# A change to a kernel

A Trainium2 kernel in raw Bass. Each change is traced through the code before it is run; then its result is given, and at the end why.

## The inputs

From the reference program:

~~~python
kernel_name = 'mk_conv_seq_d4_conv_nhwc96_r2_2deded'
~~~

The reference program's inputs, by name, type and shape:

~~~text
x: float32 [8, 64, 64, 48]
L0_conv_w_qkv: float32 [48, 144]
L0_conv_b_qkv: float32 [144]
L0_conv_w_ln: float32 [48, 48]
L0_conv_b_ln: float32 [48]
L0_conv_bn_gamma: float32 [48]
L0_conv_bn_beta: float32 [48]
L0_conv_bn_mean: float32 [48]
L0_conv_bn_var: float32 [48]
L0_conv_w1: float32 [1, 1, 96, 96]
L0_conv_b1: float32 [96]
L0_conv_w2: float32 [3, 3, 96, 96]
L0_conv_b2: float32 [96]
L0_conv_w3: float32 [1, 1, 96, 48]
L0_conv_b3: float32 [48]
L1_conv_dw_kernel: float32 [3, 3, 1, 48]
L1_conv_dw_bias: float32 [48]
L1_conv_pw_kernel: float32 [1, 1, 48, 48]
L1_conv_pw_bias: float32 [48]
L1_conv_gamma: float32 [48]
L1_conv_beta: float32 [48]
L1_conv_moving_mean: float32 [48]
L1_conv_moving_var: float32 [48]
L2_conv_Wr: float32 [48, 4]
L2_conv_br: float32 [4]
L2_conv_Wpw: float32 [4, 48, 192]
L2_conv_bpw: float32 [4, 192]
L2_conv_Wdw: float32 [4, 3, 3, 192]
L2_conv_bdw: float32 [4, 192]
L2_conv_Wpwl: float32 [4, 192, 48]
L2_conv_bpwl: float32 [4, 48]
L2_conv_g1: float32 [192]
L2_conv_b1: float32 [192]
L2_conv_m1: float32 [192]
L2_conv_v1: float32 [192]
L2_conv_g2: float32 [192]
L2_conv_b2: float32 [192]
L2_conv_m2: float32 [192]
L2_conv_v2: float32 [192]
L2_conv_g3: float32 [48]
L2_conv_b3: float32 [48]
L2_conv_m3: float32 [48]
L2_conv_v3: float32 [48]
L3_conv_dw_kernel: float32 [3, 3, 1, 48]
L3_conv_dw_bias: float32 [48]
L3_conv_pw_kernel: float32 [1, 1, 48, 48]
L3_conv_pw_bias: float32 [48]
L3_conv_gamma: float32 [48]
L3_conv_beta: float32 [48]
L3_conv_moving_mean: float32 [48]
L3_conv_moving_var: float32 [48]
~~~

## The kernel

This version passes the check below. Parts that the changes do not touch are left out, as marked.

~~~python
from contextlib import ExitStack
import concourse.bass as bass
from concourse import mybir
F32 = mybir.dt.float32
F32R = mybir.dt.float32r
ALU = mybir.AluOpType
ACT = mybir.ActivationFunctionType
AX = mybir.AxisListType
IMAGES, H, W, C = 8, 64, 64, 48
C2 = 2 * C
TOKENS = H * W
PAIRS = H // 2
# ... lines 13 to 15 left out
EXPERTS = 4
M = 192
M1 = 128
M2 = M - M1
TAPS = 9
WP = W + 2
BANK = 512
CHUNKS = TOKENS // BANK
PCHUNKS = HALF // BANK
ROWS = BANK // W
X_AT, ONE_AT, K_AT, TOK = 0, C, C + 1, 2 * C + 1
ODD_AT = 64
P2 = ODD_AT + C
SUMS = 2 * C + 1
# ... lines 30 to 42 left out
E_BOTTOM, E_OTHER, E_ALL = M1, M1 + M2, M1 + 3 * M2
# ... lines 44 to 51 left out
class Ring:
    def __init__(self, banks, readers, first_free=False):
        assert len(readers) % 2 == 0
        self.banks, self.readers, self.first_free = banks, readers, first_free
    def bank(self, k):
        return self.banks[k % 2]
    def take(self, pe, image, k):
        sem, each, nth = self.readers[k - 2]
        if k >= 2:
            pe.wait_ge(sem, image * each + nth)
        elif not self.first_free and (not isinstance(image, int) or image > 0):
            pe.wait_ge(sem, image * each)
        return self.banks[k % 2]
# ... lines 65 to 68 left out
        self.engine, self.image, self.k = engine, image, 0
# ... lines 70 to 75 left out
def columns(ap, offset, dims):
    return bass.AP(ap.tensor, ap.offset + offset, [list(ap.ap[0])] + [list(d) for d in dims])
# ... lines 78 to 80 left out
def conv_chain_kernel(nc, a, out):
    ctx = ExitStack()
    with ctx:
        def sb(name, shape, dt=F32):
            return ctx.enter_context(nc.sbuf_tensor(name, shape, dt))
# ... lines 86 to 88 left out
            return a[name].rearrange("(o n) -> o n", o=1)
        col0 = sb("col0", [P2, Z_ROWS])
        b2c = sb("b2c", [C2, 1])
# ... lines 92 to 98 stand in the diff
        inv0 = sb("inv0", [C + 1, 1])
        qk_mean = sb("qk_mean", [P2 + 1, 2])
        qkw = sb("qkw", [P2 + 1, C2])
        wva_aug = sb("wva_aug", [SUMS, C2])
        w1_q, w1_x = sb("w1_q", [P2, C2]), sb("w1_x", [P2 + 1, C2])
        w2_h, w2_l = sb("w2_h", [128, TAPS, C2], F32R), sb("w2_l", [128, TAPS, C2], F32R)
        w2_row = sb("w2_row", [C2, 3, C2], F32R)
        w3p = sb("w3p", [C2, ODD_AT])
# ... lines 107 to 113 stand in the diff
        s1, s2, u, r = (sb(n, [128, k, 2 * RUN]) for n, k in (("s1", 2), ("s2", 1), ("u", 2), ("r", 1)))
        twin = sb("twin", [P2, P2])
        rk = sb("rk", [P2, 1])
        gs = sb("gs", [P2, SUMS])
        msum, mean = sb("msum", [P2, PCHUNKS]), sb("mean", [P2, 1])
# ... lines 119 to 126 stand in the diff
        tok = sb("tok", [128, RUN, 2, TOK])
        q2 = sb("q2", [128, RUN, P2])
# ... lines 129 to 133 left out
        y1_parts = sb("y1_parts", [128, 2, H + 2, WP], F32R)
        y1_h, y1_h_again = (y1_parts[0:C2, part, :, :] for part in range(2))
        y2 = [t[0:C2, 0:2, :].rearrange("p a n -> p (a n)") for t in (xq, y1)]
        v = sb("v", [P2, 2, BANK])
# ... lines 138 to 144 stand in the diff
        dwa = sb("dwa", [128, H, W])
        dwb = sb("dwb", [128, PAIRS, W])
# ... lines 147 to 153 left out
        def scratch(partitions, width):
            at = scratch_used[0]
            scratch_used[0] += width
            assert scratch_used[0] <= (H + 2) * WP
            return h1a_flat[0:partitions, at:at + width]
        tab0, tab96, tab192 = scratch(Z_ROWS, C), scratch(T_ROWS, P2), scratch(U_ROWS, M)
# ... lines 160 to 163 left out
        norm3, norm1 = scratch(C, C), scratch(M1, M)
# ... lines 165 to 170 left out
        banks = [ctx.enter_context(nc.psum_tensor(f"bank{n}", [128, BANK], F32)) for n in range(8)]
# ... lines 172 to 174 left out
        cleared, masks_ready = sem("cleared"), sem("masks_ready")
# ... lines 176 to 179 left out
        rw_done, expand_done, project_done, l3_done, outt_done = (sem(n) for n in ("rw_done", "expand_done", "project_done", "l3_done", "outt_done"))
# ... lines 181 to 192 left out
        apart_copied, shifts_copied = ([sem(f"{n}_copied{p}") for p in range(PIECES)] for n in ("apart", "shifts"))
# ... lines 194 to 209 left out
        B_W3, B_L1, B_RW, B_HALO, B_E = 0, (4, 5, 6, 7), 8, 9, 10
        ring_b = Ring(banks[2:4], [(v_ready, PCHUNKS, n + 1) for n in range(PCHUNKS)]
# ... lines 212 to 279 left out
        def load(dst, src):
            loads.append((dst, src))
# ... lines 282 to 297 left out
        for n, names in norms.items():
            for r0, name in zip((T_VAR, T_GAMMA, T_MEAN, T_BETA), names):
                load(*both(tab96, r0 + n - L1, 1, row(name)))
        for r0, name in ((T_DWB1, "L1_conv_dw_bias"), (T_PWB1, "L1_conv_pw_bias"),
                         (T_DWB3, "L3_conv_dw_bias"), (T_PWB3, "L3_conv_pw_bias")):
            load(*both(tab96, r0, 1, row(name)))
        load(*both(tab96, T_BPWL, EXPERTS, a["L2_conv_bpwl"]))
        for r0, name in ((T_S1, "L1_conv_dw_kernel"), (T_S3, "L3_conv_dw_kernel")):
            dw = a[name].rearrange("h w o c -> h (w o) c")
            for g, (even, odd) in enumerate(((1, 2), (0, 1), (None, 0), (2, None))):
                for par, kh in enumerate((even, odd)):
                    if kh is not None:
                        load(tab96[r0 + 3 * g:r0 + 3 * g + 3, par * ODD_AT:par * ODD_AT + C], dw[kh])
# ... lines 311 to 324 stand in the diff
        for r0, name in ((U_VAR, "L2_conv_v1"), (U_VAR + 1, "L2_conv_v2"), (U_GAMMA, "L2_conv_g1"),
                         (U_GAMMA + 1, "L2_conv_g2"), (U_MEAN, "L2_conv_m1"), (U_MEAN + 1, "L2_conv_m2"),
                         (U_BETA, "L2_conv_b1"), (U_BETA + 1, "L2_conv_b2")):
            load(tab192[r0:r0 + 1, :], row(name))
        for r0, rows, src in ((U_BPW, EXPERTS, a["L2_conv_bpw"]), (U_BDW, EXPERTS, a["L2_conv_bdw"]),
                              (U_WDW, EXPERTS * TAPS, a["L2_conv_Wdw"].rearrange("e h w m -> (e h w) m"))):
            load(tab192[r0:r0 + rows, :], src)
# ... lines 332 to 334 left out
        def y1_view(tile, k):
            r0 = 1 + 2 * ROWS * (k // 2) + k % 2
            return tile[:, r0:r0 + 2 * ROWS - 1:2, 1:W + 1]
        def tokens(at):
            return columns(tok[:, :, :, :], at, [[2 * TOK, RUN], [TOK, 2], [1, C]])
        def queries():
            return columns(q2[:, :, :], 0, [[P2, RUN], [ODD_AT, 2], [1, C]])
        def by_token(tile, at):
            return tile[:, at, :].rearrange("p (i b) -> p i b", b=2)
        def each_channel(tile, at):
            return columns(tile[:, at, :], 0, [[2, RUN], [1, 2], [0, C]])
        def token(par, i, at, n):
            return tok[:, i, par, at:at + n]
        def after(engine, semaphore, value):
            if not isinstance(value, int) or value > 0:
                engine.wait_ge(semaphore, value)
# ... lines 351 to 357 stand in the diff
            for n, tile in enumerate(cleared_tiles):
                nc.vector.memset(tile[:], 0.0).then_inc(cleared, 1)
            steps = [0]
            def step(instruction, name=None):
                instruction.then_inc(prep_dve, 1)
                steps[0] += 1
                dve.wait_ge(prep_dve, steps[0])
                if name is not None:
                    marks[name] = steps[0]
# ... lines 367 to 370 left out
            step(nc.vector.memset(q2[:, :, C:ODD_AT], 1.0))
            step(nc.vector.memset(w1_x[:, :], 0.0))
            step(nc.vector.memset(xcm[C2:P2 + 1, :], 1.0))
            step(nc.vector.memset(ones[:], 1.0))
            def fold_norm(inv, shift, gamma, mean, beta):
                step(nc.vector.reciprocal(inv, inv))
                step(nc.vector.tensor_tensor(inv, inv, gamma, ALU.mult))
# ... lines 378 to 431 left out
                step(nc.vector.tensor_copy(colm[:, :, :], banks[6][:, 0:2 * 64].rearrange("p (c u) -> p c u", c=2)[:, :, 0:U_ROWS]), "columns")
                step(nc.vector.tensor_scalar_add(inv96[:, L1:], col96[:, T_VAR:T_VAR + 3], BN_EPS))
                step(nc.vector.tensor_scalar_add(invm[:, :, :], colm[:, :, U_VAR:U_VAR + 2], BN_EPS), "variances")
            def prepare_pairs():
# ... lines 436 to 439 left out
                step(nc.vector.tensor_scalar(norm1[0:M2, M1:M], ident[0:M2, 0:M2], invm[0:M2, 1, 0:1], None, ALU.mult))
                step(nc.vector.tensor_scalar(norm3[:, :], ident[0:C, 0:C], inv96[0:C, L2:L2 + 1], None, ALU.mult))
                dve.wait_ge(prep_pe, 12)
                for n, (layer, s0, pwb) in enumerate(((L1, T_S1, T_PWB1), (L3, T_S3, T_PWB3))):
                    step(nc.vector.scalar_tensor_tensor(out=conv_bias[:, n:n + 1], in0=banks[7][0:P2, 64 + n:65 + n],
                                                        scalar=col96[:, pwb:pwb + 1], in1=inv96[:, layer:layer + 1],
                                                        op0=ALU.add, op1=ALU.mult))
                    step(nc.vector.tensor_tensor(conv_bias[:, n:n + 1], conv_bias[:, n:n + 1], shift96[:, layer:layer + 1], ALU.add))
                    step(nc.vector.tensor_tensor(wt_f.rearrange("p (k g o) -> p k g o", k=3, g=4),
                                                 columns(col96[:, :], s0, [[1, 3], [3, 4], [0, C]]),
                                                 columns(pw[layer][:, :], 0, [[0, 3], [0, 4], [1, C]]), ALU.mult))
                    own, beside = (wt_f.rearrange("p (k b g o) -> p k b g o", k=3, b=2, g=2)[:, :, b, :, :] for b in range(2))
                    for src, parts in ((own, [t[layer][0:P2, :, :] for t in (wt_h, wt_l)]),
                                       (beside, [t[:, :, :].bitcast(F32R) for t in wt_beside[layer]])):
                        hi, lo = (columns(t, 0, [[P2, 3], [ODD_AT, 2], [1, C]]) for t in parts)
# ... lines 455 to 457 left out
            def prepare_experts():
                for tile in (pc, lin, lin_const):
# ... lines 460 to 468 stand in the diff
                step(nc.vector.memset(mask_half[:, :], 0.0))
                for half in range(2):
                    step(nc.vector.memset(mask_half[half * M2:(half + 1) * M2, half:half + 1], 1.0))
                for c in range(2):
                    w_in = colm[:, c, U_WDW:U_ROWS].rearrange("p (e t) -> p t e", e=EXPERTS)
                    step(nc.vector.tensor_scalar(lin[:, Y_DW + c * TAPS:Y_DW + (c + 1) * TAPS, :], w_in,
                                                 invm[:, c, 1:2], None, ALU.mult))
                    step(nc.vector.tensor_scalar(lin[:, Y_DWB + c, :], colm[:, c, U_BDW:U_BDW + EXPERTS], invm[:, c, 1:2], None, ALU.mult))
                    step(nc.vector.tensor_scalar(lin[:, Y_B1 + c, :], colm[:, c, U_BPW:U_BPW + EXPERTS], invm[:, c, 0:1], None, ALU.mult))
                    step(nc.vector.tensor_copy(lin_const[:, Y_DWB + c:Y_DWB + c + 1], shiftm[:, c, 1:2]))
                    step(nc.vector.tensor_copy(lin_const[:, Y_B1 + c:Y_B1 + c + 1], shiftm[:, c, 0:1]))
                step(nc.vector.tensor_scalar(lin[0:P2, Y_B3, :], col96[:, T_BPWL:T_BPWL + EXPERTS], inv96[:, L2:L2 + 1], None, ALU.mult))
                step(nc.vector.tensor_copy(lin_const[0:P2, Y_B3:Y_B3 + 1], shift96[:, L2:L2 + 1]))
                step(nc.vector.memset(h1a[:, 0:H + 2:H + 1, :], 0.0))
                step(nc.vector.memset(h1a[:, :, 0:WP:WP - 1], 0.0))
            def norms_begin(image):
                attn_chain.begin(dve, image)
                dve.wait_ge(squared, 16 * image + 16)
                attn_chain(nc.vector.tensor_reduce(by_token(s1, 1), tokens(K_AT), axis=AX.X, op=ALU.add))
# ... lines 488 to 490 left out
            def scale_k(image):
                dve.wait_ge(u_ready, 2 * image + 1)
                k = tokens(K_AT)
                nc.vector.tensor_tensor(k, k, each_channel(u, 1), ALU.mult).then_inc(k_scaled, 1)
# ... lines 495 to 507 left out
            def norms_end(image):
# ... lines 509 to 513 left out
                nc.vector.tensor_tensor(q, q, each_channel(r, 0), ALU.mult).then_inc(q_scaled, 1)
                attn2_chain.end()
            def sums_apart(image):
                bank = ring_a.bank(A_G)
                dve.wait_ge(g_done, 2 * image + 2)
                for at in (0, ODD_AT):
                    nc.vector.tensor_copy(gs[at:at + C, :], bank[at:at + C, 0:SUMS]).then_inc(gs_ready, 1)
            def sums_out(image):
# ... lines 522 to 525 left out
                nc.vector.tensor_tensor(gm[:, :], both_parities, gram_mask[:, :], ALU.mult).then_inc(gt_ready, 1)
# ... lines 527 to 530 left out
            def conv1_weights(image):
# ... lines 532 to 535 left out
                nc.vector.tensor_scalar(w1_q[:, :], bank[0:P2, 0:C2], rk[:, 0:1], None, ALU.mult).then_inc(w1_ready, 1)
# ... lines 537 to 541 left out
            def depthwise(image, s0, s1):
                for s in range(s0, s1):
# ... lines 544 to 552 left out
                    nc.vector.scalar_tensor_tensor(out=dst, in0=tap_input(n, t), scalar=weight,
                                                   in1=dst, op0=ALU.mult, op1=ALU.add).then_inc(tap_step, 1)
            def depthwise_last(chosen):
                for n, t in LAST_STEPS[chosen]:
# ... lines 557 to 560 left out
                    if t == 0:
                        nc.vector.tensor_scalar(dst, taps[0], weight, dyn_last[:, Y_DWB + c:Y_DWB + c + 1],
                                                ALU.mult, ALU.add).then_inc(tap_step, 1)
                    else:
                        if (n, t - 1) in LAST_STEPS:
                            dve.wait_ge(tap_step, last_value(n, t - 1))
                        nc.vector.scalar_tensor_tensor(out=dst, in0=taps[t], scalar=weight,
                                                       in1=dst, op0=ALU.mult, op1=ALU.add).then_inc(tap_step, 1)
            def halo_out(f):
                bank = ring_b.bank(B_HALO)
                dve.wait_ge(expand_done, 13 * f + 1)
                for n, (half, r) in enumerate(((slice(0, M2), PAIRS + 1), (slice(M2, M1), 0))):
                    nc.vector.tensor_scalar(h1b[half, r, 1:W + 1], bank[half, n * W:(n + 1) * W],
                                            dyn_of(f)[half, Y_B1 + 1:Y_B1 + 2], 0.0, ALU.add, ALU.max).then_inc(h1b_ready, 1)
            def h1b_rows(f, n):
                par, g = n % 2, n // 2
                r0 = 1 + 2 * ROWS * g + par
                dve.wait_ge(expand_done, 13 * f + n + 2)
                nc.vector.tensor_scalar(h1b[:, r0:r0 + 2 * ROWS - 1:2, 1:W + 1],
                                        ring_b.bank(B_E + n)[:, :].rearrange("p (j w) -> p j w", w=W),
                                        dyn_of(f)[:, Y_B1 + 1:Y_B1 + 2], 0.0, ALU.add, ALU.max).then_inc(h1b_ready, 1)
            def conv1_out(image, f):
                if image is not None:
                    after(dve, l3_done, PCHUNKS * (image - 1))
                    after(dve, x2_copied, 16 * X2_COPIES * image)
                    nc.vector.memset(y1_parts[APART:C2, 0, 1:H + 1, 0:WP:WP - 1].bitcast(F32), 0.0).then_inc(edge_cleared, 1)
# ... lines 587 to 601 left out
            def conv2_out(f, back):
                for k in range(CHUNKS):
# ... lines 604 to 612 left out
                    nc.vector.scalar_tensor_tensor(out=dst, in0=ring_c.bank(C_2 + k)[0:C2, :],
                                                   scalar=b2c[:, 0:1], in1=dst,
                                                   op0=ALU.add, op1=ALU.max).then_inc(y2_ready, 1)
# ... lines 616 to 619 left out
            def w3_out(f, m):
# ... lines 621 to 623 left out
                nc.vector.scalar_tensor_tensor(
                    out=v[:, m % 2, :], in0=ring_b.bank(B_W3 + m)[0:P2, :], scalar=col0[:, Z_B3:Z_B3 + 1],
                    in1=xcm[0:P2, m * BANK:(m + 1) * BANK], op0=ALU.add, op1=ALU.add).then_inc(v_ready, 1)
# ... lines 627 to 643 left out
            def mean_out(f):
                dve.wait_ge(x2_ready, PCHUNKS * f + PCHUNKS)
                nc.vector.tensor_reduce(mean[:, :], msum[:, :], axis=AX.X, op=ALU.add).then_inc(mean_sum, 1)
                dve.wait_ge(mean_sum, f + 1)
                nc.vector.scalar_tensor_tensor(out=mean_b[:, :], in0=ones[0:P2, :], scalar=mean[:, 0:1], in1=ones[0:P2, :],
                                               op0=ALU.mult, op1=ALU.mult).then_inc(mean_ready, 1)
            def route(f):
                dve.wait_ge(rw_done, f + 1)
                nc.vector.scalar_tensor_tensor(out=rwz[:, :], in0=ring_b.bank(B_RW)[:, 0:EXPERTS], scalar=1.0 / TOKENS, in1=br[:, :],
                                               op0=ALU.mult, op1=ALU.add).then_inc(rwz_ready, 1)
# ... lines 654 to 658 left out
            def mix_weights(f):
# ... lines 660 to 666 left out
                parts = ((slice(0, M1), slice(0, M1)), (slice(E_OTHER, E_OTHER + M2), slice(M1, M)))
# ... lines 668 to 683 left out
            def iteration(f, attn, back):
                conv2_out(f, back)
                if attn is not None:
                    nc.vector.memset(tok[:, :, :, ONE_AT], 1.0)
                    nc.vector.memset(q2[:, :, C:ODD_AT], 1.0).then_inc(one_placed, 1)
# ... lines 689 to 806 left out
        def wait(sp, semaphore, value):
            if not isinstance(value, int) or value > 0:
                sp.wait_ge(semaphore, value)
                sp.sem_inc(sync_waits, 1)
# ... lines 811 to 818 left out
        def load_xt(sp, image):
            src = x_rows(image)
            wait(sp, conv2_done, CHUNKS * image)
# ... lines 822 to 825 left out
        def copy_beside(sp, n, m):
# ... lines 827 to 830 left out
            own, dst = a_parts[n][:, :, :, :].bitcast(F32), b_parts.bitcast(F32)
# ... lines 832 to 841 left out
        def copy_thirds(sp, image):
            wait(sp, edge_cleared, image + 1)
            for p in range(PIECES):
                rows = slice(1 + p * H // PIECES, 1 + (p + 1) * H // PIECES)
                first, second = (y1_parts[:, part, rows, :].bitcast(F32).rearrange("p h w -> p (h w)") for part in range(2))
                low = y1_l[:, rows, :].bitcast(F32).rearrange("p h w -> p (h w)")
                wait(sp, y1h_ready, CHUNKS * image + 2 * p + 2)
                sp.dma_start(second[0:C2, :], first[0:C2, :]).then_inc(apart_copied[p], 16)
                wait(sp, y1l_ready, POOL_CHUNKS * image + min(2 * p + 2, POOL_CHUNKS))
                if p == PIECES - 1:
                    wait(sp, y1l_last, image + 1)
                    wait(sp, y1l_edges, (PIECES + 2) * (image + 1))
                sp.dma_start(first[C2:128, :], low[THIRD:2 * THIRD, :]).then_inc(apart_copied[p], 16)
                sp.dma_start(second[C2:128, :], low[2 * THIRD:C2, :]).then_inc(apart_copied[p], 16)
                wait(sp, apart_copied[p], 48 * (image + 1))
                for shift in (1, 2):
                    sp.dma_start(low[shift * THIRD:(shift + 1) * THIRD, :-shift], low[0:THIRD, shift:]).then_inc(shifts_copied[p], 16)
        def copy_x2(sp, f, half):
# ... lines 860 to 865 stand in the diff
                wait(sp, project_done, 2 * (PCHUNKS * (f - 1) + chunks))
# ... lines 867 to 873 stand in the diff
        def store(sp, image, chunks=range(4), steps=range(STEP)):
            wait(sp, ot_ready, 4 * image + chunks.stop)
            store_chunks(sp, image, chunks, steps)
        def store_chunks(queue, image, chunks, steps):
            dst = out[image].rearrange("(i j b) w c -> j b w i c", j=STEP, b=2)
            runs = slice(chunks.start * RUN // 4, chunks.stop * RUN // 4)
# ... lines 880 to 883 left out
        def beside_l1(sp, f, quarters):
            for m in quarters:
                chunks = min(m + 2, PCHUNKS)
                wait(sp, ah1_ready, PCHUNKS * f + chunks)
                wait(sp, al1_ready, PCHUNKS * f + chunks)
                wait(sp, conv2_done, CHUNKS * f + m + 2)
                copy_beside(sp, L1, m)
        def beside_l3(sp, b, l1_images, quarters=range(PCHUNKS)):
            for m in quarters:
                wait(sp, l1_done, PCHUNKS * l1_images - 3 + m)
                chunks = min(m + 2, PCHUNKS)
                wait(sp, ah3_ready, PCHUNKS * b + chunks)
                wait(sp, al3_ready, PCHUNKS * b + chunks)
# ... lines 897 to 954 left out
        def _(pool):
            nc.gpsimd.memset(ident[:, :], 0.0).then_inc(masks_ready, 1)
            nc.gpsimd.memset(gram_mask[:, :], 0.0).then_inc(masks_ready, 1)
            pool.wait_ge(masks_ready, 2)
            nc.gpsimd.affine_select(out=ident[:, :], in_=ident[:, :], compare_op=ALU.not_equal, fill=1.0,
                                    base=0, pattern=[[-1, 128]], channel_multiplier=1).then_inc(masks_ready, 1)
            for at in (0, ODD_AT):
# ... lines 962 to 967 stand in the diff
                    pool.wait_ge(y1h_ready, CHUNKS * image + k + 1)
                    pool.wait_ge(y1_max, CHUNKS * image + k + 1)
# ... lines 970 to 975 left out
                    if k % 2 == 0:
                        r0 = 1 + 2 * ROWS * (k // 2)
                        nc.gpsimd.memset(zeros[:, r0:r0 + 2 * ROWS, 0:WP:WP - 1], 0.0).then_inc(y1l_edges, 1)
# ... lines 979 to 982 left out
        def _(pe):
            def transpose_x(image, chunks):
                for n in chunks:
# ... lines 986 to 989 left out
                    for m in range(4):
                        i = 4 * n + m
                        last = nc.tensor.transpose(bank[0:P2, m * 128:(m + 1) * 128], q2[:, i, :], ident[:, :])
                    last.then_inc(xt_done, 1)
            pe.wait_ge(norm_loaded, 16 * NORM_LOADS)
            pe.wait_ge(masks_ready, 5)
            nc.tensor.matmul(banks[0][ODD_AT:P2, 0:Z_ROWS], tab0[:, :], ident[0:Z_ROWS, 0:Z_ROWS], start=True, stop=True)
            nc.tensor.matmul(banks[0][0:C, 0:Z_ROWS], tab0[:, :], ident[0:Z_ROWS, 0:Z_ROWS], start=True, stop=True).then_inc(prep_pe, 1)
            pe.wait_ge(prep_dve, marks["bn_fold"])
            nc.tensor.matmul(banks[2][0:P2 + 1, 0:3 * C], bn_fold[:, :], wqkv[:, :], start=True, stop=True).then_inc(prep_pe, 1)
            nc.tensor.matmul(banks[3][0:C, 0:C + 1], wqkv[:, 2 * C:3 * C], bn_fold[:, ODD_AT:], start=True, stop=True).then_inc(prep_pe, 1)
# ... lines 1001 to 1007 left out
            for at in (0, ODD_AT):
                rows = banks[6][at:at + C + 1, 0:C2]
                nc.tensor.matmul(rows, p1b[:, C:C2 + 1], w1a[:, :], start=True, stop=False)
                last = nc.tensor.matmul(rows, ident[0:C2 + 1, C:C2 + 1], w1b[:, :], start=False, stop=True)
            last.then_inc(prep_pe, 1)
            pe.wait_ge(prep_dve, marks["attention"])
            def prepare_columns():
                pe.wait_ge(loaded, 16 * len(loads))
                pe.wait_ge(y1_max, CHUNKS)
                nc.tensor.transpose(banks[7][0:P2, 0:T_ROWS], tab96[:, :], ident[0:T_ROWS, 0:T_ROWS]).then_inc(prep_pe, 1)
                nc.tensor.transpose(banks[6][:, 0:U_ROWS], tab192[:, 0:M1], ident[0:U_ROWS, 0:U_ROWS]).then_inc(prep_pe, 1)
                for half in range(2):
                    nc.tensor.matmul(banks[6][half * M2:(half + 1) * M2, 64:64 + U_ROWS], tab192[:, M1:M],
                                     ident[0:U_ROWS, 0:U_ROWS], start=True, stop=True).then_inc(prep_pe, 1)
            def prepare_biases():
                pe.wait_ge(prep_dve, marks["columns"])
# ... lines 1024 to 1026 left out
            def attention_scores(image, rounds):
                for r in rounds:
# ... lines 1029 to 1036 left out
                    for m in range(4):
                        i = 4 * r + m
                        for par, rows in enumerate((slice(0, ODD_AT), slice(ODD_AT, P2 + 1))):
                            last = nc.tensor.matmul(score_bank(2 * r + par)[:, m * C2:(m + 1) * C2],
                                                    xcm[rows, i * 128:(i + 1) * 128], qkw[rows, :], start=True, stop=True)
                            if m == 3:
                                last.then_inc(qk_done, 1)
            def attention_sums(image, runs):
# ... lines 1045 to 1049 left out
                for i in runs:
                    for par, at in enumerate((0, ODD_AT)):
                        last = nc.tensor.matmul(bank[at:at + C, 0:SUMS], token(par, i, K_AT, C), token(par, i, X_AT, SUMS),
                                                start=i == 0, stop=i == RUN - 1)
                        if i == RUN - 1:
                            last.then_inc(g_done, 1)
# ... lines 1056 to 1058 left out
            def attention_weights(image, back):
                bank = ring_a.take(pe, image, A_M2)
# ... lines 1061 to 1064 left out
                nc.tensor.matmul(bank[0:P2, C2:C2 + 1], gm[:, :], ones[0:SUMS, 0:1], start=True, stop=True).then_inc(m2_done, 1)
            def conv1(image, f):
                for j in range(PCHUNKS + 1):
                    units = expand_beside[j] if f is not None else ()
                    if j < PCHUNKS:
                        if j == 0:
                            pe.wait_ge(q_scaled, image + 1)
                        bank = ring_a.take(pe, image, A_XQ + j)
# ... lines 1073 to 1084 stand in the diff
                    for par in range(2):
                        ring_c.take(pe, image, C_1 + par)
                    if f is not None:
# ... lines 1088 to 1094 left out
                pixels = slice(j * BANK, (j + 1) * BANK)
                for par, at in enumerate((0, ODD_AT)):
                    nc.tensor.matmul(conv1_bank(2 * j + par)[0:C2, :], w1_q[at:at + C, :], xq[at:at + C, j % 2, :],
                                     start=True, stop=False)
                for par, at in enumerate((0, ODD_AT)):
                    nc.tensor.matmul(conv1_bank(2 * j + par)[0:C2, :], w1_x[at:at + C + 1, :], xcm[at:at + C + 1, pixels],
                                     start=False, stop=True).then_inc(conv1_done, 1)
            def conv2(image, first=False):
                pe.wait_ge(edge_cleared, image + 1)
                for k in range(CHUNKS):
# ... lines 1105 to 1110 left out
                    for part, wgt in enumerate((w2_l, w2_h)):
                        for t in range(TAPS):
                            rows, cols = pixels(t // 3, t % 3)
# ... lines 1114 to 1117 left out
                    for kh in range(3):
                        rows, cols = pixels(kh, 0)
                        last = nc.tensor.matmul(bank[0:C2, :], w2_row[:, kh, :], y1_l[:, rows, cols], start=False, stop=kh == 2)
                    last.then_inc(conv2_done, 1)
# ... lines 1122 to 1127 left out
            def w3(image, m):
# ... lines 1129 to 1131 left out
                for par in range(2):
                    last = nc.tensor.matmul(bank[par * ODD_AT:(par + 1) * ODD_AT, :], w3p[:, :], rows[:, :, par, :], start=True, stop=True)
                    last.then_inc(w3_done, 1)
            def pair_conv(image, layer, ring, places, done, chunks):
                for m in chunks:
# ... lines 1137 to 1143 left out
                    for n, (wgt, part) in enumerate(((wt_h, 0), (wt_l, 0), (wt_h, 1))):
                        own, beside = a_parts[layer][:, part, 1:PAIRS + 1, :], b_parts[:, part, :, :]
                        for kw in range(3):
                            nc.tensor.matmul(bank[0:P2, :], wgt[layer][:, kw, :], own[:, rows, kw:kw + W],
                                             start=n + kw == 0, stop=False)
                        nc.tensor.matmul(bank[0:P2, :], wgt[layer][:, 3, :], beside[:, rows, 1:W + 1], start=False, stop=False)
                        last = nc.tensor.matmul(bank[0:P2, :], wgt[layer][:, 4, :], beside[:, rows, 2:W + 2], start=False, stop=n == 2)
                    last.then_inc(done, 1)
            def routing(image):
                bank = ring_b.take(pe, image, B_RW)
                pe.wait_ge(mean_ready, image + 1)
                nc.tensor.matmul(bank[:, 0:EXPERTS], mean_b[:, :], wr[:, :], start=True, stop=True).then_inc(rw_done, 1)
            def expand_rows(out_ap, at, par, rows, start, stop):
                src = x2[par][:, rows, 1:W + 1]
                nc.tensor.matmul(out_ap, ew_h[:, at:at + M1], src, start=start, stop=False)
                return nc.tensor.matmul(out_ap, ew_l[:, at:at + M1], src, start=False, stop=stop)
            def expand_halo(image):
                pe.wait_ge(weight_chain.sem, weight_chain.each * (image + 1))
                pe.wait_ge(x2_copied, 16 * X2_COPIES * (image + 1))
                bank = ring_b.take(pe, image, B_HALO)
# ... lines 1164 to 1176 stand in the diff
                for nth in chosen:
                    n, b = PE_CHUNKS[nth], PE_BANKS[nth]
                    if b == 4:
                        pe.wait_ge(outc_ready, PCHUNKS * (LAST - 1) + 2)
                    for t in range(TAPS):
                        r0 = n * ROWS + t // 3
                        last = nc.tensor.matmul(banks[b][:, :], tap_diag[:, t * 128:(t + 1) * 128],
                                                h1a[:, r0:r0 + ROWS, t % 3:t % 3 + W], start=t == 0, stop=t == TAPS - 1)
                    last.then_inc(taps_done, 1)
            def project_x2(bank, m):
                rows = slice(m * ROWS, (m + 1) * ROWS)
                nc.tensor.matmul(bank[0:P2, :], pick[:, :], x2[1][:, rows, 1:W + 1], start=True, stop=False)
                return nc.tensor.matmul(bank[0:C, :], pick[:, ODD_AT:P2], x2[0][:, rows, 1:W + 1], start=False, stop=False)
            def project(image, chunks, begun=False):
                for m in chunks:
                    bank = banks[PROJECT_BANKS[m]] if begun else ring_d.take(pe, image, D_P + m)
# ... lines 1193 to 1200 left out
                    for n, (part, src) in enumerate(((0, first), (1 + m // 2, other))):
                        for par in range(2):
                            last = nc.tensor.matmul(bank[par * ODD_AT:par * ODD_AT + C, :], pc[:, part, :], src[:, :, par, :],
                                                    start=False, stop=n == 1)
                            if n == 1:
                                last.then_inc(project_done, 1)
            def out_tokens(image, chunks):
                for n in chunks:
                    bank = ring_d.take(pe, image, D_OUT[n])
                    pe.wait_ge(outc_ready, PCHUNKS * image + n + 1)
                    for m in range(4):
                        i = 4 * n + m
                        last = nc.tensor.transpose(bank[:, m * P2:(m + 1) * P2], outc_of(image)[:, i * 128:(i + 1) * 128], ident[0:P2, 0:P2])
                    last.then_inc(outt_done, 1)
            def l1(image, chunks):
                pair_conv(image, L1, ring_b, B_L1, l1_done, chunks)
# ... lines 1217 to 1223 left out
            def iteration(f, attn, back):
                conv2(f, first=back is None)
                if back is None:
                    pe.wait_ge(prep_dve, marks["pairs"])
                    pe.wait_ge(wt_placed, 16 * WT_COPIES)
# ... lines 1229 to 1235 stand in the diff
                w3(f, PCHUNKS - 1)
                l1(f, (0, 1))
# ... lines 1238 to 1263 left out
                if back is not None:
                    out_tokens(back, (2,))
# ... lines 1266 to 1273 stand in the diff
                project(back, (0,))
                w3(f, PCHUNKS - 1)
# ... lines 1276 to 1279 left out
                    project_x2(banks[PROJECT_BANKS[m]], m).then_inc(x2_read, 1)
                l3(back, (0,))
# ... lines 1282 to 1293 stand in the diff
                project(f, (0, 1))
                last_taps(f, (2,))
# ... lines 1296 to 1308 left out
        def _(act):
# ... lines 1310 to 1334 left out
            def conv1_slope(image, f):
                for j in range(PCHUNKS + 1):
                    units = expand_beside[j] if f is not None else ()
# ... lines 1338 to 1340 left out
                            act.wait_ge(conv1_done, CHUNKS * image + 2 * (j - 1))
                        nc.scalar.activation(xq[:, j % 2, :], ring_a.bank(A_XQ + j)[0:P2, :], ACT.Copy).then_inc(xq_ready, 1)
                    elif f is not None:
# ... lines 1344 to 1350 stand in the diff
                        act.wait_ge(conv1_done, CHUNKS * image + k)
                        if k > Y1_BUFFERS:
                            act.wait_ge(y1l_ready, POOL_CHUNKS * image + k - Y1_BUFFERS)
                        else:
# ... lines 1355 to 1363 stand in the diff
                    act.wait_ge(h1a_ready, H1A_WRITES * (image + 1))
                if n == 1:
# ... lines 1366 to 1378 left out
            def taps_out(nth):
                n, b = PE_CHUNKS[nth], PE_BANKS[nth]
                act.wait_ge(taps_done, nth + 1)
                nc.scalar.activation(dwa[:, n * ROWS:(n + 1) * ROWS, :], banks[b][:, :].rearrange("p (j w) -> p j w", w=W),
# ... lines 1383 to 1454 left out
            def h1a_rows(f, n):
                par, g = n % 2, (n - 4) // 2
                r0 = 1 + 2 * ROWS * g + par
                act.wait_ge(expand_done, 13 * f + n + 2)
                nc.scalar.activation(h1a[:, r0:r0 + 2 * ROWS - 1:2, 1:W + 1],
                                     ring_b.bank(B_E + n)[:, :].rearrange("p (j w) -> p j w", w=W), ACT.Relu,
                                     bias=dyn_of(f)[:, Y_B1:Y_B1 + 1]).then_inc(h1a_ready, 1)
# ... lines 1462 to 1580 left out
~~~

## The check

Each version is built for the chip and then run in the instruction-level simulator with its race detector on. The run must end, and the outputs must be finite and agree with the reference within bounds. A version can fail by a data race, a semaphore race, a deadlock, NaN or inf, wrong values, a read of memory that it has not written, or a refusal by the build. The simulator fills memory that was never written with NaN and refuses most reads of bytes that still belong to an earlier tile. The race detector takes semaphore waits and drains, with what follows from them, as order. Queue order serves between TensorE's matmuls and transposes, except in the row-tile case below; on another engine it does not order a compute instruction's write after an earlier compute instruction's read, whatever the distance. It also counts as data races, when nothing orders them, two engines on one PSUM bank and 32-partition quadrant, reads included; two matmuls from different row tiles of one tiling mode into one bank and quadrant; and two Pool instructions in which different Q7 cores both read or both write the same 16 partitions, the cores being counted from each operand's start partition. A wait on an engine's compute instruction covers its earlier compute instructions. Most reads of SBUF or PSUM bytes last written under another tensor's name are refused, padding included.

## Change 1, to the kernel above

~~~diff
--- before.py
+++ after.py
@@ -92,7 +92,7 @@
         ident = sb("ident", [128, 128])
         ones = sb("ones", [128, 128])
         gram_mask = sb("gram_mask", [SUMS, P2])
-        pick = sb("pick", [C2, P2], F32R)
+        pick = sb("pick", [P2, P2], F32R)
         mask_half = sb("mask_half", [128, 2])
         inv96, shift96 = sb("inv96", [P2, 4]), sb("shift96", [P2, 4])
         invm, shiftm = sb("invm", [128, 2, 2]), sb("shiftm", [128, 2, 2])
@@ -107,7 +107,7 @@
         b2s = sb("b2s", [C2, 1])
         wt_h, wt_l = ({n: sb(f"wt_{part}{n}", [128, 5, P2], F32R) for n in (L1, L3)} for part in "hl")
         conv_bias = sb("conv_bias", [P2, 2])
-        wpw = sb("wpw", [C2, EXPERTS, M])
+        wpw = sb("wpw", [P2, EXPERTS, M])
         wr, br = sb("wr", [P2, EXPERTS]), sb("br", [128, EXPERTS])
         wpl = sb("wpl", [128, EXPERTS, 2, C])
         lin, lin_const = sb("lin", [128, Y_ALL, EXPERTS]), sb("lin_const", [128, Y_ALL])
@@ -119,8 +119,8 @@
         rwz, rw = sb("rwz", [128, EXPERTS]), sb("rw", [128, EXPERTS])
         dyn = sb("dyn", [128, Y_ALL])
         routed = sb("routed", [P2, M])
-        wk, mean_b = routed[0:C2, :], routed[:, 0:128]
-        ew_h, ew_l = (sb(n, [C2, E_ALL], F32R) for n in ("ew_h", "ew_l"))
+        wk, mean_b = routed[:, :], routed[:, 0:128]
+        ew_h, ew_l = (sb(n, [P2, E_ALL], F32R) for n in ("ew_h", "ew_l"))
         pc = sb("pc", [128, 3, C])
         with nc.sbuf_tensor("y1_low", [128, (H + 2) * WP], F32R) as y1_low:
             y1_l = y1_low[0:C2, :].rearrange("p (h w) -> p h w", w=WP)
@@ -138,7 +138,7 @@
         a_parts = {n: sb(f"a_parts{n}", [128, 2, PAIRS + 2, WP], F32R) for n in (L1, L3)}
         a_h, a_l = ({n: a_parts[n][0:P2, part, :, :] for n in (L1, L3)} for part in range(2))
         b_parts = y1_parts[:, :, 1:PAIRS + 1, :]
-        x2 = [sb(f"x2_{name}", [C2, PAIRS, WP], F32R) for name in ("even", "odd")]
+        x2 = [sb(f"x2_{name}", [P2, PAIRS, WP], F32R) for name in ("even", "odd")]
         x2_h, x2_l = (y1_parts[0:P2, part, PAIRS + 1:H + 1, 1:W + 1] for part in range(2))
         h1a = sb("h1a", [128, H + 2, WP])
         h1b = sb("h1b", [128, PAIRS + 2, WP])
@@ -311,14 +311,15 @@
         w3_rows = a["L0_conv_w3"].rearrange("a b i o -> (a b i) o")
         load(w3p[:, 0:C], w3_rows)
         for par in range(2):
-            half, apart = slice(par * C, (par + 1) * C), slice(par * ODD_AT, par * ODD_AT + C)
+            apart = slice(par * ODD_AT, par * ODD_AT + C)
             for n, name in ((L1, "L1_conv_pw_kernel"), (L3, "L3_conv_pw_kernel")):
                 load(columns(pw[n][apart, :], 0, [[ODD_AT, 2], [1, C]]), twice(a[name].rearrange("a b i o -> (a b i) o")))
             wpw_src = a["L2_conv_Wpw"].rearrange("e c m -> c e m")
-            load(wpw[half, :, :], wpw_src)
+            load(wpw[apart, :, :], wpw_src)
             load(wr[apart, :], a["L2_conv_Wr"])
             wpl_src = a["L2_conv_Wpwl"].rearrange("e m f -> m e f")
             load(wpl[par * M2:(par + 1) * M2, :, 1, :], wpl_src[M1:M])
+        load(wpw[C:ODD_AT, :, :], wpw_src[0:ODD_AT - C])
         load(wpl[:, :, 0, :], wpl_src[0:M1])
         br_row = row("L2_conv_br")
         load(br[:, :], bass.AP(br_row.tensor, br_row.offset, [[0, 128], [1, EXPERTS]]))
@@ -351,7 +352,7 @@
         marks = {}
         H1B_WRITES, H1A_WRITES = 6, 8
         POOL_CHUNKS = CHUNKS - 1
-        expand_beside = ((2,), (3, 4), (5, 6), (7, 8), (9, 10, 11))
+        expand_beside = ((2, 3), (4, 5), (6, 7), (8, 9), (10, 11))
         block = ctx.enter_context(nc.Block())
         @block.vector
         def _(dve):
@@ -460,9 +461,9 @@
                     step(nc.vector.memset(tile[:], 0.0))
                 for tile in (pick, ew_h, ew_l):
                     step(nc.vector.memset(tile[:, :].bitcast(F32), 0.0))
-                step(nc.vector.tensor_tensor(pick[:, ODD_AT:P2], ident[0:C2, 0:C], ident[0:C2, C:C2], ALU.add))
+                step(nc.vector.tensor_tensor(pick[:, ODD_AT:P2], ident[0:P2, 0:C], ident[0:P2, ODD_AT:P2], ALU.add))
                 dve.wait_ge(prep_pe, 15)
-                step(nc.vector.tensor_tensor(wpw[:, :, :], wpw[:, :, :], columns(banks[7][0:C2, :], 192, [[0, EXPERTS], [1, M]]), ALU.mult))
+                step(nc.vector.tensor_tensor(wpw[:, :, :], wpw[:, :, :], columns(banks[7][0:P2, :], 192, [[0, EXPERTS], [1, M]]), ALU.mult))
                 step(nc.vector.tensor_tensor(wpl[:, :, :, :].rearrange("p e c f -> p (e c) f"),
                                              wpl[:, :, :, :].rearrange("p e c f -> p (e c) f"),
                                              columns(banks[7][:, :], 128, [[0, 2 * EXPERTS], [1, C]]), ALU.mult))
@@ -860,6 +861,7 @@
             chunks = PCHUNKS // 2 * (half + 1)
             wait(sp, x2h_ready, PCHUNKS * f + chunks)
             wait(sp, x2l_ready, PCHUNKS * f + chunks)
+            wait(sp, masks_ready, 7)
             if f is LAST and half == 1:
                 wait(sp, x2_read, PCHUNKS // 2)
             else:
@@ -867,7 +869,8 @@
             rows = slice(half * PAIRS // 2, (half + 1) * PAIRS // 2)
             for par in range(2):
                 for part in range(2):
-                    dst = x2[par][part * C:(part + 1) * C, rows, :]
+                    at = ODD_AT * (part ^ par)
+                    dst = x2[par][at:at + C, rows, :]
                     src = y1_parts[par * ODD_AT:par * ODD_AT + C, part, PAIRS + 1 + rows.start:PAIRS + 1 + rows.stop, :]
                     dst, src = (t.bitcast(F32).rearrange("p h w -> p (h w)") for t in (dst, src))
                     sp.dma_start(dst, src).then_inc(x2_copied, 16)
@@ -962,6 +965,10 @@
                 half = gram_mask[:, at:at + C]
                 nc.gpsimd.affine_select(out=half, in_=half, compare_op=ALU.not_equal, fill=1.0,
                                         base=-(C + 1), pattern=[[-1, C]], channel_multiplier=1).then_inc(masks_ready, 1)
+            for n, tile in enumerate(x2):
+                pool.wait_ge(masks_ready, 5 + n)
+                nc.gpsimd.memset(tile[32:ODD_AT, :, :].bitcast(F32), 0.0).then_inc(masks_ready, 1)
+            pool.wait_ge(masks_ready, 7)
             def split_y1(image):
                 zeros = y1_l.bitcast(F32)
                 for k in range(POOL_CHUNKS):
@@ -1073,12 +1080,14 @@
                         for m in range(4):
                             last = nc.tensor.transpose(bank[0:P2, m * 128:(m + 1) * 128], q2[:, 4 * j + m, :], ident[:, :])
                         last.then_inc(xqt_done, 1)
-                    for n in units[:1]:
-                        expand(f, n)
+                    if j < PCHUNKS:
+                        for n in units[:1]:
+                            expand_pair(f, n)
                     if j > 0:
                         conv1_pair(image, f, j - 1)
-                    for n in units[1:]:
-                        expand(f, n)
+                    if j == PCHUNKS:
+                        for n in units[:1]:
+                            expand_pair(f, n)
             def conv1_pair(image, f, j):
                 if j == 0:
                     pe.wait_ge(w1_ready, image + 1)
@@ -1164,13 +1173,21 @@
                 half = PAIRS // 2
                 expand_rows(bank[:, 0:W], E_OTHER, 0, slice(half, half + 1), True, True)
                 expand_rows(bank[:, W:2 * W], E_BOTTOM, 1, slice(half - 1, half), True, True).then_inc(expand_done, 1)
-            def expand(image, n):
-                bank = ring_b.take(pe, image, B_E + n)
-                par, g = n % 2, (n if n < 4 else n - 4) // 2
-                parts = (((E_OTHER, g), (E_BOTTOM, g + 2)) if n < 4 else ((0, g),))
-                for part, (at, g) in enumerate(parts):
-                    last = expand_rows(bank[:, :], at, par, slice(g * ROWS, (g + 1) * ROWS), part == 0, part == len(parts) - 1)
-                last.then_inc(expand_done, 1)
+            def expand_pair(image, n):
+                pair = [ring_b.take(pe, image, B_E + n + par) for par in range(2)]
+                g = (n if n < 4 else n - 4) // 2
+                parts = [(at, slice(r * ROWS, (r + 1) * ROWS))
+                         for at, r in (((E_OTHER, g), (E_BOTTOM, g + 2)) if n < 4 else ((0, g),))]
+                for nth, (at, rows) in enumerate(parts):
+                    for par in range(2):
+                        nc.tensor.matmul(pair[par][:, :], ew_h[:, at:at + M1], x2[par][:, rows, 1:W + 1], start=nth == 0, stop=False)
+                for nth, (at, rows) in enumerate(parts):
+                    for par in range(2):
+                        own = slice(par * ODD_AT, par * ODD_AT + C)
+                        last = nc.tensor.matmul(pair[par][:, :], ew_l[own, at:at + M1], x2[par][own, rows, 1:W + 1],
+                                                start=False, stop=nth == len(parts) - 1)
+                        if nth == len(parts) - 1:
+                            last.then_inc(expand_done, 1)
             def last_taps(image, chosen):
                 pe.wait_ge(diag_ready, TAPS)
                 pe.wait_ge(h1a_ready, H1A_WRITES * (image + 1))
@@ -1229,7 +1246,7 @@
                     nc.tensor.matmul(banks[7][:, 128:128 + C], ones[0:C, :], norm3[:, :], start=True, stop=True).then_inc(prep_pe, 1)
                     for n in range(2):
                         rows, cols = slice(0, (M1, M2)[n]), slice(n * M1, (M1, M)[n])
-                        nc.tensor.matmul(banks[7][0:C2, 192 + cols.start:192 + cols.stop], ones[rows, 0:C2], norm1[rows, cols],
+                        nc.tensor.matmul(banks[7][0:P2, 192 + cols.start:192 + cols.stop], ones[rows, 0:P2], norm1[rows, cols],
                                          start=True, stop=True).then_inc(prep_pe, 1)
                 if back is not None:
                     project(back, (0,))
@@ -1266,8 +1283,7 @@
                 expand_halo(f)
                 if back is not None:
                     out_tokens(back, (3,))
-                expand(f, 0)
-                expand(f, 1)
+                expand_pair(f, 0)
                 conv1(attn, f)
             def last_iteration(f, back):
                 conv2(f)
@@ -1282,12 +1298,11 @@
                 routing(f)
                 project(back, (2, 3), begun=True)
                 expand_halo(f)
-                for n in range(6):
-                    expand(f, n)
+                for n in range(0, 6, 2):
+                    expand_pair(f, n)
                 for m in range(1, PCHUNKS):
                     l3(back, (m,))
-                    expand(f, 2 * m + 4)
-                    expand(f, 2 * m + 5)
+                    expand_pair(f, 2 * m + 4)
                     out_tokens(back, (m - 1,))
                 out_tokens(back, (PCHUNKS - 1,))
                 last_taps(f, (0, 1))
@@ -1344,7 +1359,7 @@
                         after(act, stored, 16 * STORES * f)
                         act.wait_ge(h1b_ready, H1B_WRITES * (f + 1))
                         first_tap(f, 0)
-                    for n in units[:1]:
+                    for n in units if j < PCHUNKS else ():
                         if n >= 4:
                             h1a_rows(f, n)
                     for k in (2 * j - 1, 2 * j) if j > 0 else ():
@@ -1355,9 +1370,8 @@
                             after(act, y1l_last, image)
                         nc.scalar.activation(y1[:, (k - 1) % Y1_BUFFERS, :], conv1_bank(k - 1)[0:C2, :], ACT.Copy, scale=SLOPE)\
                             .then_inc(y1_slope, 1)
-                    for n in units[1:]:
-                        if n >= 4:
-                            h1a_rows(f, n)
+                    for n in units if j == PCHUNKS else ():
+                        h1a_rows(f, n)
             def first_tap(image, n):
                 _, dst, c, _ = unit(n)
                 if n == OTHER_UNITS:
~~~

### Trace

1. Hunks in order.
- `pick`, `wpw`, `ew_h`, `ew_l` and the two `x2` tiles grow from C2=96 to P2=112 partitions. `wk` becomes all of `routed`.
- Loads: `wpw` goes to 0:48 and 64:112, plus one new load to 48:64.
- `expand_beside` is regrouped into five pairs.
- `pick` is built from `ident[0:P2, ODD_AT:P2]`, and the `wpw` scaling reads `banks[7][0:P2, 192:384]`.
- `copy_x2` gains `wait(sp, masks_ready, 7)` and new destination partitions.
- Pool gains two memsets of `x2[32:64]`, with `masks_ready` at 6 and 7.
- PE: `expand` becomes `expand_pair`, and its calls in `conv1`, `iteration` and `last_iteration` change. The norm1 matmul writes P2 rows.
- ACT: `h1a_rows` calls move within `conv1_slope`.

2. Space. Only partition counts grow; free sizes are unchanged, and a tile reserves its bytes on all partitions. No sum is needed.

3. Placement of `x2`. `at = ODD_AT * (part ^ par)`. For par 0, hi is at 0 and lo at 64. For par 1, hi is at 64 and lo at 0. `own = slice(par * ODD_AT, par * ODD_AT + C)` gives 0:48 and 64:112, the hi part each time. So `ew_h` over 112 rows gives ew_h·(hi+lo), and `ew_l[own]` gives ew_l·hi. Only the lo·lo product is dropped, a second-order term. The halo still uses all rows of both weights and keeps that product.

4. Gap rows 48:64: could they be NaN? For `x2`, Pool clears 32:64 and the DMA later overwrites 32:48, so 48:64 stays zero. For `wpw`, `load(wpw[C:ODD_AT, :, :], wpw_src[0:ODD_AT - C])` gives 16 finite rows, equal to the partition count 64-48. `ew_h` and `ew_l` are cleared whole by the memset. The product in the gap is finite times zero. `pick` in the gap: `ident[48:64, 0:48]` and `ident[48:64, 64:112]` are both zero. Rows 0:48 and 64:112 are identities, so `project_x2` still sums hi and lo.

5. Order of the Pool memset and the DMA over 32:48. `masks_ready` reaches 2 from memsets, 3 from ident, and 5 after the two `gram_mask` selects, agreeing with `pe.wait_ge(masks_ready, 5)`. Memset 0 waits for 5 and gives 6; memset 1 waits for 6 and gives 7; Pool then waits for 7. Pool core shares differ, because the operand starts at 32 and not 0, but every neighbour is separated by a wait. SP waits for 7 before its DMA. PE reads after `x2_copied`, which follows SP's wait. The chain covers the gap rows too.

6. Is there a semaphore race on `masks_ready`? Only Pool increments it in the printed lines, and each of the two new increments sits behind a wait for the previous count. The value 5 cannot be met by a later increment out of order. The new `wait` also does `sp.sem_inc(sync_waits, 1)`; no reader of `sync_waits` is printed, and nothing rests on one here.

7. `banks[7]` reads. The norm1 matmuls now touch partitions 96:112 as well. Their bank already had the norm3 output on all 128 partitions in the same stretch, behind `pe.wait_ge(prep_dve, marks["pairs"])`. DVE reads only after `dve.wait_ge(prep_pe, 15)`. The increment count is unchanged. `ones[rows, 0:P2]` has M=112, which is legal.

8. `expand_pair` banks. B_E=10 and n is even, so `pair[0]` is ring_b's even bank and `pair[1]` its odd one. The K=48 matmuls use row tile 0 into `pair[0]` and row tile 64 into `pair[1]`. Could two row tiles of one mode meet in one bank? Par fixes both the bank and the row tile in every pair. The K=112 ones use the whole array. `conv1_pair` uses both row tiles, but in the conv1 banks, again with one parity each for w1_q and w1_x. The Trainium skill (PSUM page) says different row tiles may not access one bank at once; here they do not.

9. Accumulation. For n=0: ew_h E_OTHER g=0 with start, then E_BOTTOM g=2, then both ew_l products, stop on the last. One start per bank. For n=4 there is a single part at 0. The two groups lie in different banks, so neither start clears the other's bits.

10. `expand_done`: halo 1, then 2 per pair over 6 pairs = 13. `h1b_rows` waits 13f+n+2: n=0 needs 2, given by par 0's final matmul; n=1 needs 3, by par 1's. n=11 needs 13. While a reader takes `pair[0]`, PE is still writing `pair[1]`, another bank.

11. Deadlock in `conv1`? j=0: `expand_pair(2)` waits for the readers of n=0 and 1. j=1: transposes, then `expand_pair(4)` waits for the readers of n=2 and 3, now ahead of `conv1_pair(0)`. Those are DVE `h1b_rows`; DVE lines 587 to 601 are left out. If they follow `expand_beside`, n=2 and 3 both fall at j=0, before any conv1 output; a fixed order cannot be judged.
ACT at j=1: xq copy, h1a 4 and 5, then slopes 1 and 2, which need `conv1_pair(0)`. PE issues the pair (4,5) before that, so ACT advances. j=2: the xq copy waits `conv1_done` 2, met at PE j=1; `expand_pair(6)` needs readers 4 and 5, already done ahead of the slopes. j=4: PE runs `conv1_pair(3)`, then `expand_pair(10)`; ACT runs slopes 7 and 8, then h1a 10 and 11. The orders agree.

12. `last_iteration`: pairs 0, 2, 4, then 6, 8, 10 after each l3. Pair (6,7) waits for the readers of 4 and 5. Formerly `expand(7)` waited for 5 one expand later; the ACT order there is not printed, but the natural order 4, 5 meets it.

13. `x2` and weight reuse. `copy_x2` keeps its wait on `project_done` or `x2_read`, and its count of eight DMAs. All expands stay ahead of those projects in PE order, whose matmuls complete in program order.

14. `wk` now has 112 rows. `mix_weights` lines 660 to 666 and 668 to 683 are left out; a fixed 0:C2 scalar there would not match, yet none is visible. `rw` has 128 partitions, enough for 112.

15. Weighing. The riskiest new access is PE's read of `x2` rows 48:64, closed by `wait(sp, masks_ready, 7)` ahead of the copies. The next is the earlier ring wait at j=1, which rests on DVE `h1b_rows` in lines left out; the printed ACT lines agree with PE's order. No printed line yields a fault, so a pass is expected; the remaining doubt lies in the unseen `mix_weights` and DVE `conv1_out`.

Verdict before the run: it passes the check (chance of passing: 75 in 100).

### Result

The version passed the check. It also gave the right result on a Trainium2 chip.

## Why change 1 passed

A near version failed with a data race:

~~~text
RaceCondition: Serialization hazard (Pool instruction with Q7 core 2 writing SBUF partitions 32-47 then Pool instruction with Q7 core 0 writing SBUF partitions 32-47): the earlier instruction is Pool instruction #10 and engine Pool is only synchronized with Pool instructions through #6 when the current instruction issues; two Q7 cores both reading, or both writing, the same 16 SBUF partitions at the same time can corrupt data and hang the Pool engine (seen on trn2 hardware). Make the Pool engine wait for the earlier instruction's completion before it issues the current one.
Earlier instruction:
[cut]
~~~

From that version to this one:

~~~diff
--- before.py
+++ after.py
@@ -966,6 +966,8 @@
                 nc.gpsimd.affine_select(out=half, in_=half, compare_op=ALU.not_equal, fill=1.0,
                                         base=-(C + 1), pattern=[[-1, C]], channel_multiplier=1).then_inc(masks_ready, 1)
-            for tile in x2:
+            for n, tile in enumerate(x2):
+                pool.wait_ge(masks_ready, 5 + n)
                 nc.gpsimd.memset(tile[32:ODD_AT, :, :].bitcast(F32), 0.0).then_inc(masks_ready, 1)
+            pool.wait_ge(masks_ready, 7)
             def split_y1(image):
                 zeros = y1_l.bitcast(F32)
~~~

The easiest place to break was the new Pool loop `nc.gpsimd.memset(tile[32:ODD_AT, :, :].bitcast(F32), 0.0)`. Q7 cores are counted from an operand's start partition (a settled fact, in line with the message). The `gram_mask` selects start at partition 0, so core 2 writes partitions 32-47. The memsets start at 32, so core 0 writes 32-47. The rule, from the check and the message, is that two cores must not both write the same 16 partitions unordered. The Trainium skill's GPSIMD page adds that consecutive Pool instructions are no barrier between cores.

`pool.wait_ge(masks_ready, 5 + n)` closes it: 5 is reached only after both selects, 6 after the first memset.

The near version lacked these waits, and its message names that shape: core 2, then core 0, on 32-47, Pool synchronized only through #6 with #10 outstanding. The message cut hides the operands, so the pair is likely a `gram_mask` select and the first `x2` memset.

The trailing `pool.wait_ge(masks_ready, 7)` orders the memsets before the start-0 `y1_l` memset in `split_y1`, where core 2 again holds 32-47. Removing only that line was not run. SP's `wait(sp, masks_ready, 7)` separately orders the memsets before the copies into `x2`.

The trace in hindsight. Step 5 decided it: it counted `masks_ready` through 3, 5, 6 and 7, observed that "Pool core shares differ", and found a wait at every neighbour. That is the hazard of the near run. Step 15 ranked the gap read of `x2` as riskiest instead, though step 5 already held the reason. 

Steps 11 and 12 rested partly on left-out DVE and ACT lines, and step 14 on the left-out body of `mix_weights`. The pass settles those doubts for the check, and the chip's right result agrees.

To carry over. When a Pool instruction is added whose operand starts at another partition than its neighbours' do, map the Q7 cores from each start and look for a completion wait on both sides wherever different cores write the same 16 partitions, even in different tensors.
